# A change to a kernel

A Trainium2 kernel in raw Bass for eight cores. Each change is traced through the code before it is run; then its result is given, and at the end why.

## The inputs

The reference program's inputs, by name, type and shape, before any split over the cores:

~~~text
dense_ctx: float32 [1024, 16]
ids: int32 [1024, 39]
tbl_0: float32 [1000, 32]
tbl_1: float32 [1250, 32]
tbl_2: float32 [1000, 32]
tbl_3: float32 [1250, 32]
tbl_4: float32 [1000, 32]
tbl_5: float32 [1250, 32]
tbl_6: float32 [12500, 32]
tbl_7: float32 [1000, 32]
tbl_8: float32 [12500, 32]
tbl_9: float32 [12500, 32]
tbl_10: float32 [12500, 32]
tbl_11: float32 [125000, 32]
tbl_12: float32 [1250, 32]
tbl_13: float32 [1000, 32]
tbl_14: float32 [12500, 32]
tbl_15: float32 [125000, 32]
tbl_16: float32 [1250, 32]
tbl_17: float32 [1250, 32]
tbl_18: float32 [125000, 32]
tbl_19: float32 [12500, 32]
tbl_20: float32 [125000, 32]
tbl_21: float32 [125000, 32]
tbl_22: float32 [12500, 32]
tbl_23: float32 [12500, 32]
tbl_24: float32 [1250, 32]
tbl_25: float32 [1000, 32]
tbl_26: float32 [125000, 32]
tbl_27: float32 [12500, 32]
tbl_28: float32 [12500, 32]
tbl_29: float32 [12500, 32]
tbl_30: float32 [1000, 32]
tbl_31: float32 [1250, 32]
tbl_32: float32 [1000, 32]
tbl_33: float32 [1000, 32]
tbl_34: float32 [12500, 32]
tbl_35: float32 [1250, 32]
tbl_36: float32 [12500, 32]
tbl_37: float32 [1250, 32]
tbl_38: float32 [12500, 32]
W_top1: float32 [208, 512]
b_top1: float32 [512]
W_top2: float32 [512, 256]
b_top2: float32 [256]
W_top3: float32 [256, 1]
L0_rec_W1: float32 [1521, 128]
L0_rec_W2: float32 [2496, 128]
~~~

## The kernel

This version passes the check below. Lines that stand in the diff are not repeated here, as marked.

~~~python
from contextlib import ExitStack
import numpy as np
import concourse.bass as bass
from concourse import mybir
# ... lines 5 to 10 stand in the diff
B = B_ALL // CORES
K1, K2 = 128, 128
H = K1 // 2
DENSE = 16
TOP1, TOP2 = 512, 256
P = 128
Q = P // D
R = 4
BLOCK = Q * R
NBLK = B // BLOCK
NB = R * P
A = P // BLOCK
GATHERS = -(-F // A)
FPAD = GATHERS * A
PARTS = 3
PF = PARTS * FPAD
GROUPS = 3
GF = GROUPS * F
SHIFTS = [4, 3]
# ... lines 30 to 70 stand in the diff
            return ctx.enter_context(nc.sbuf_tensor(name, shape, dt))
        def pb(name, shape):
            return ctx.enter_context(nc.psum_tensor(name, shape, F32))
        def sem(name):
            return ctx.enter_context(nc.semaphore(name))
        ids_raw = sb("ids_raw", [P, NBLK + 1, GATHERS], mybir.dt.int32)
        idx = sb("idx", [P, NBLK, GATHERS], mybir.dt.int32)
# ... lines 78 to 135 stand in the diff
        parts_ready = sem("parts_ready")
        xt_in_psum = sem("xt_in_psum")
# ... lines 138 to 146 stand in the diff
        h1_turned = sem("h1_turned")
        h1_ready = sem("h1_ready")
# ... lines 149 to 370 stand in the diff
        def _(pe):
# ... lines 372 to 499 stand in the diff
    nc = bacc.Bacc("TRN2", target_bir_lowering=False, num_devices=1)
    per_core = [{} for _ in range(CORES)]
    def give(name, a, split=False):
        whole = None if split else np.ascontiguousarray(a)
        for core, arrays in enumerate(per_core):
            arrays[name] = np.ascontiguousarray(a[core]) if split else whole
        a = per_core[0][name]
        return nc.dram_tensor(name, a.shape, mybir.dt.from_np(a.dtype), kind="ExternalInput").ap()
    tables = [np.asarray(inputs[f"tbl_{f}"]) for f in range(F)]
    fields = np.minimum(np.arange(FPAD), F - 1)
    ids = np.asarray(inputs["ids"])[:, fields].reshape(CORES, NBLK, Q, R, GATHERS, A)
    ids = ids.transpose(0, 2, 3, 5, 1, 4).reshape(CORES, P, NBLK, GATHERS)
    start = np.concatenate([[0], np.cumsum([len(t) for t in tables])]).astype(np.int32)[fields]
    start = np.tile(start.reshape(GATHERS, A).T, (BLOCK, 1))
    ids = np.concatenate([ids, np.broadcast_to(start[None, :, None], (CORES, P, 1, GATHERS))], axis=2)
    w1 = np.asarray(inputs["L0_rec_W1"]).reshape(F, F, K1)
    forward = np.zeros((GF, CHUNKS, H), w1.dtype)
    mirrored = np.zeros((GF, CHUNKS, H), w1.dtype)
    for p in range(RIGHTS):
        for s in range(SHIFTS[p]):
            i, j = pair_fields(p, s)
            forward[:, chunk(s, p)], mirrored[:, chunk(s, p)] = w1[i, j, 0:H], w1[j, i, 0:H]
    forward[(GROUPS - 1) * F:, chunk(0, RIGHTS - 1)] = 0
    mirrored[(GROUPS - 1) * F:, chunk(0, RIGHTS - 1)] = 0
    w2 = np.asarray(inputs["L0_rec_W2"]).reshape(F, H, K2)
    w2_rows = np.zeros((P, I2, K2), w2.dtype)
    for odd in range(2):
        steps = len(range(odd, F, 2))
        w2_rows[odd * H:(odd + 1) * H, :steps] = w2[odd::2].transpose(1, 0, 2)
    kept = np.zeros((2, P, KEPT_STEPS, K1 - H), w1.dtype)
    for at, n, i in kept_places():
        kept[0, at:at + i + 1, n] = w1[i, :i + 1, H:]
        kept[1, at:at + i, n] = w1[:i, i, H:]
    out = nc.dram_tensor("out", (B, 1), F32, kind="ExternalOutput").ap()
    dlrm_tower(
        nc, give("ids", ids, split=True), give("table", np.concatenate(tables)),
        give("one_hot", one_hot()), give("identity", np.eye(P, dtype=np.float32)),
        give("w1_pairs", forward), give("w1_mirrored", mirrored),
        give("w1_kept", kept[0]), give("w1_kept_mirrored", kept[1]), give("w2", w2_rows),
        give("w_top1", np.asarray(inputs["W_top1"])),
        give("b_top1", np.asarray(inputs["b_top1"]).reshape(M1, P).T),
        give("w_top2", np.asarray(inputs["W_top2"]).reshape(M1, P, TOP2).transpose(1, 0, 2)),
        give("b_top2", np.asarray(inputs["b_top2"]).reshape(M2, P).T),
        give("w_top3", np.asarray(inputs["W_top3"]).reshape(M2, P).T),
        give("dense_t", np.asarray(inputs["dense_ctx"]).reshape(CORES, B, DENSE).transpose(0, 2, 1), split=True), out)
    results = run_bass_kernel_spmd(nc, per_core, core_ids=list(range(CORES))).results
    return np.concatenate([results[core]["out"] for core in range(CORES)], axis=0)
~~~

## The check

Each version is built for the chip and then run in the instruction-level simulator with its race detector on. The run must end, and the outputs must be finite and agree with the reference within bounds. A version can fail by a data race, a semaphore race, a deadlock, NaN or inf, wrong values, a read of memory that it has not written, or a refusal by the build. The simulator fills memory that was never written with NaN and refuses most reads of bytes that still belong to an earlier tile.

## Change 1, to the kernel above

~~~diff
--- before.py
+++ after.py
@@ -5,6 +5,7 @@
 from concourse.alu_op_type import AluOpType as ALU
 F32 = mybir.dt.float32
 BF16 = mybir.dt.bfloat16
+U16 = mybir.dt.uint16
 ACT = mybir.ActivationFunctionType
 CORES = 8
 B_ALL, F, D = 1024, 39, 32
@@ -30,41 +31,42 @@
 RIGHTS = len(SHIFTS)
 LEFTS = max(SHIFTS)
 CHUNKS = sum(SHIFTS)
-SHIFT_ROWS = 120
 HALF = NB // 2
 QF = Q * F
 GRAM = H + F
-DIAGS = 3
 RUNS = 2
 RRUN = R // RUNS
 I2 = -(-F // 2)
-LOW = D
-LOW_STEPS = LOW // 4
-HIGH_STEPS = -(-(F - LOW) // 2)
-KEPT_STEPS = LOW_STEPS + HIGH_STEPS
-KEPT_WAIT = 7
+KEPT_STEPS = I2
 M1, M2 = TOP1 // P, TOP2 // P
-EARLY = 2
 PIECES = [(0, GATHERS - 1), (GATHERS - 1, GATHERS)]
+UNITS = [(0, 1), (2, 3), (4, 5), (6,), (7,)]
+LEFT_BANKS = 3
+PROD_SLOTS = 4
+DIAGS = 4
+ONE = 0x3F80
+def unit_of(n):
+    return next(u for u, blocks in enumerate(UNITS) if n in blocks)
 def partners(s):
     return sum(s < n for n in SHIFTS)
 def chunk(s, p):
     return sum(partners(t) for t in range(s)) + p
+def shift_of(c):
+    return next(s for s in range(LEFTS) if c < chunk(s, partners(s)))
 def pair_fields(p, s):
     g, i = np.divmod(np.arange(GF), F)
     return (i + s) % F, (i + CHUNKS * g + sum(SHIFTS[:p + 1]) - 1) % F
 def kept_places():
-    low = [(LOW * (i % 4), i // 4, i) for i in range(LOW)]
-    high = [(H * ((i - LOW) % 2), LOW_STEPS + (i - LOW) // 2, i) for i in range(LOW, F)]
-    return low + high
+    return [(H * (i % 2), i // 2, i) for i in range(F)]
 def one_hot():
-    out = np.zeros((PF, 1 + RIGHTS, P), np.float32)
-    arrays = [np.arange(P) % F] + [pair_fields(p, 0)[1] for p in range(RIGHTS)]
+    out = np.zeros((P, LEFTS + RIGHTS + 1, P), np.uint16)
+    arrays = [pair_fields(0, s)[0] for s in range(LEFTS)] + [pair_fields(p, 0)[1] for p in range(RIGHTS)]
     for n, field in enumerate(arrays):
         for part in range(PARTS):
-            out[part * FPAD + field, n, np.arange(len(field))] = 1.0
+            out[part * FPAD + field, n, np.arange(GF)] = ONE
+    out[np.arange(P), LEFTS + RIGHTS, np.arange(P)] = ONE
     return out
-def dlrm_tower(nc, ids, table, one_hot_sel, identity, w1_pairs, w1_mirrored, w1_kept, w1_kept_mirrored,
+def dlrm_tower(nc, ids, table, one_hot_bits, identity, w1_pairs, w1_mirrored, w1_kept, w1_kept_mirrored,
                w2, w_top1, b_top1, w_top2, b_top2, w_top3, dense_t, out):
     with ExitStack() as ctx:
         def sb(name, shape, dt=F32):
@@ -78,58 +80,64 @@
         rows = sb("rows", [P, NBLK, GATHERS, D])
         xh = sb("xh", [P, NBLK, R, H + PF])
         xt = sb("xt", [PF, 2, NB], BF16)
-        left = sb("left", [P, 2, LEFTS, NB])
-        prod = sb("prod", [GF, 2, CHUNKS, NB])
-        h1t = sb("h1t", [P, 2, HALF])
+        right = sb("right", [P, 2, RIGHTS, NB])
+        prod = sb("prod", [GF, PROD_SLOTS, CHUNKS, NB])
+        h1t = sb("h1t", [P, 2, NB])
         xdiag = sb("xdiag", [P, DIAGS, R, Q, F])
         gh = sb("gh", [P, I2, NBLK, Q, R])
         gx = sb("gx", [P, KEPT_STEPS, NBLK, Q, R])
-        sel = sb("sel", [PF, 1 + RIGHTS, P], BF16)
+        bits = sb("bits", [P, LEFTS + RIGHTS + 1, P], U16)
         ident = sb("ident", [P, P])
-        ident_b = sb("ident_b", [P, P], BF16)
         w1s = sb("w1s", [GF, CHUNKS, H])
+        w1a = sb("w1a", [GF, CHUNKS, H])
+        w1b = sb("w1b", [GF, CHUNKS, H])
         w2s = sb("w2s", [P, I2, K2])
         w1k = sb("w1k", [P, KEPT_STEPS, K1 - H])
         w1k_a = sb("w1k_a", [P, KEPT_STEPS, K1 - H])
         w1k_b = sb("w1k_b", [P, KEPT_STEPS, K1 - H])
-        wt1a = sb("wt1a", [K2, TOP1])
-        wt1b = sb("wt1b", [H + DENSE, TOP1])
+        wt1_2 = sb("wt1_2", [K2, TOP1])
+        wt1_1 = sb("wt1_1", [P, TOP1])
+        wt1_d = sb("wt1_d", [DENSE, TOP1])
         wt2 = sb("wt2", [P, M1, TOP2])
         wt3 = sb("wt3", [P, M2])
         bt1 = sb("bt1", [P, M1])
         bt2 = sb("bt2", [P, M2])
-        z2 = sb("z2", [K2, B])
-        z1 = sb("z1", [H + DENSE, B])
+        dense = sb("dense", [DENSE, B])
+        z = sb("z", [P, 2, B])
         t1 = sb("t1", [P, M1, B])
         t2 = sb("t2", [P, M2, B])
         y = sb("y", [1, B])
-        sel_raw = sb("sel_raw", [PF, 1 + RIGHTS, P])
-        w1a = sb("w1a", [GF, CHUNKS, H])
-        w1b = sb("w1b", [GF, CHUNKS, H])
-        ps_right = pb("ps_right", [P, 2, RIGHTS, NB])
-        ps_main = pb("ps_main", [P, 2, NB])
-        ps_left = pb("ps_left", [P, NB])
+        ps_left = pb("ps_left", [P, LEFT_BANKS, NB])
+        ps_turn = pb("ps_turn", [P, NB])
+        ps_main = pb("ps_main", [P, NB])
+        ps_h1 = pb("ps_h1", [P, NB])
         ps_gram = pb("ps_gram", [P, NB])
-        ps_xt = ps_left[:].bitcast(BF16)[0:PF, 0:NB]
+        ps_z = pb("ps_z", [P, NB])
+        ps_xt = ps_turn[:].bitcast(BF16)[0:PF, 0:NB]
         high = xh[:].bitcast(BF16)[:, :, :, 2 * H + 1::2]
-        banks = ps_right[:].rearrange("p s r n -> p (s r) n")
-        NBANKS = 2 * RIGHTS
-        gram_banks = [ps_left, ps_gram]
-        def gram_of(k):
-            src = gram_banks[k][:, 0:RRUN * QF].rearrange("j (r q i) -> j i q r", r=RRUN, q=Q)
-            return src, slice(k * RRUN, (k + 1) * RRUN)
+        picks = bits[:].bitcast(BF16)
+        ident_b = picks[:, LEFTS + RIGHTS, :]
+        z2_at, z1_at = slice(0, B), slice(B, 2 * B)
+        top1_bank = [ps_left[:, m, 0:B] for m in range(LEFT_BANKS)] + [ps_main[:, 0:B]]
+        top2_bank = [ps_turn[:, 0:B], ps_gram[:, 0:B]]
+        def gram_bank(v):
+            return ps_gram if v % 2 == 0 else ps_h1
+        def gram_of(v):
+            src = gram_bank(v)[:, 0:RRUN * QF].rearrange("j (r q i) -> j i q r", r=RRUN, q=Q)
+            n, k = divmod(v, RUNS)
+            return src, n, slice(k * RRUN, (k + 1) * RRUN)
         ids_in = sem("ids_in")
-        consts_in = sem("consts_in")
+        bits_in = sem("bits_in")
+        w1_in = sem("w1_in")
+        ident_in = sem("ident_in")
         weights_in = sem("weights_in")
         idx_ready = sem("idx_ready")
         gathered = [[sem(f"gathered{n}_{piece}") for piece in range(len(PIECES))] for n in range(NBLK)]
         out_done = sem("out_done")
         diag_zeroed = sem("diag_zeroed")
-        sel_ready = sem("sel_ready")
-        ident_ready = sem("ident_ready")
+        gx_zeroed = sem("gx_zeroed")
         w1_added = sem("w1_added")
         w1_ready = sem("w1_ready")
-        gx_zeroed = sem("gx_zeroed")
         w1k_ready = sem("w1k_ready")
         x_turned = sem("x_turned")
         rest_ready = sem("rest_ready")
@@ -138,9 +146,8 @@
         xt_ready = sem("xt_ready")
         diag_ready = sem("diag_ready")
         left_in_psum = sem("left_in_psum")
-        left_ready = sem("left_ready")
-        shifted = [[sem(f"shifted{n}_{s}") for s in range(LEFTS)] for n in range(2)]
         right_in_psum = sem("right_in_psum")
+        right_ready = sem("right_ready")
         prod_ready = sem("prod_ready")
         prod_used = sem("prod_used")
         h1t_ready = sem("h1t_ready")
@@ -149,222 +156,229 @@
         gram_full = sem("gram_full")
         gh_ready = sem("gh_ready")
         gx_ready = sem("gx_ready")
-        bank_full = sem("bank_full")
-        bank_read = sem("bank_read")
+        z_full = sem("z_full")
+        z2_ready = sem("z2_ready")
+        z1_ready = sem("z1_ready")
+        top_full = sem("top_full")
+        by_act = sem("by_act")
+        by_dve = sem("by_dve")
+        y_ready = sem("y_ready")
         block = ctx.enter_context(nc.Block())
-        order = ([("sum2",), ("kept",)] + [("top1", m) for m in range(M1)] + [("top2", m) for m in range(M2)]
-                 + [("top3", 0)])
-        use = {what: n for n, what in enumerate(order)}
-        bank = {what: banks[:, n % NBANKS] for what, n in use.items()}
-        bank["kept",] = ps_main[:, NBLK % 2]
-        fourth = [slice(n * I2 // 4, (n + 1) * I2 // 4) for n in range(4)]
-        weights = [(w2s[:, fourth[0]], w2[:, fourth[0]]), (bt1[:], b_top1),
-                   (w2s[:, fourth[1]], w2[:, fourth[1]]), (bt2[:], b_top2),
-                   (w2s[:, fourth[2]], w2[:, fourth[2]]), (wt3[:], w_top3),
-                   (w2s[:, fourth[3]], w2[:, fourth[3]]), (z1[H:], dense_t),
-                   (w1k_a[:], w1_kept), (wt1b[0:H], w_top1[0:H]),
-                   (w1k_b[:], w1_kept_mirrored), (wt1b[H:], w_top1[H + K2:]),
-                   (wt1a[:], w_top1[H:H + K2]), (wt2[:], w_top2)]
-        PER_BLOCK = 2
+        weights = [(w2s[:], w2), (w1k_a[:], w1_kept), (w1k_b[:], w1_kept_mirrored),
+                   (wt2[:], w_top2), (wt1_2[:], w_top1[H:H + K2]),
+                   (wt1_1[0:H], w_top1[0:H]), (wt1_1[H:], w_top1[0:H]), (wt1_d[:], w_top1[H + K2:]),
+                   (dense[:], dense_t), (bt1[:], b_top1), (bt2[:], b_top2), (wt3[:], w_top3)]
+        W_ALL = 16 * len(weights)
+        PER_BLOCK = 3
         @block.sync
         def _(sp):
             sp.dma_start(ids_raw[:], ids).then_inc(ids_in, 16)
-            for dst, src in ((ident[:], identity), (sel_raw[:], one_hot_sel), (w1a[:], w1_pairs),
-                             (w1b[:], w1_mirrored)):
-                sp.dma_start(dst, src).then_inc(consts_in, 16)
-            for n in range(NBLK):
-                sp.wait_ge(left_ready, n + 1)
-                if n >= 2:
-                    sp.wait_ge(prod_ready, LEFTS * (n - 1))
-                for s in range(1, LEFTS):
-                    sp.dma_start(left[0:SHIFT_ROWS, n % 2, s], left[s:s + SHIFT_ROWS, n % 2, 0])\
-                      .then_inc(shifted[n % 2][s], 16)
+            sp.dma_start(bits[:], one_hot_bits).then_inc(bits_in, 16)
+            sp.dma_start(w1a[:], w1_pairs).then_inc(w1_in, 16)
+            sp.dma_start(w1b[:], w1_mirrored).then_inc(w1_in, 16)
+            sp.dma_start(ident[:], identity).then_inc(ident_in, 16)
+            for n in range(-(-len(weights) // PER_BLOCK)):
+                sp.wait_ge(prod_ready, LEFTS * (n + 1))
                 for dst, src in weights[PER_BLOCK * n:PER_BLOCK * (n + 1)]:
                     sp.dma_start(dst, src).then_inc(weights_in, 16)
         @block.gpsimd
         def _(pool):
+            def gather(n, g):
+                piece = next(k for k, (first, end) in enumerate(PIECES) if first <= g < end)
+                nc.gpsimd.indirect_dma_start(
+                    rows[:, n, g, :], None, table,
+                    bass.IndirectOffsetOnAxis(ap=idx[:, n, g:g + 1], axis=0)).then_inc(gathered[n][piece], 16)
+            def make_diag(n, q):
+                if q == 0:
+                    if n == 0:
+                        pool.wait_ge(diag_zeroed, 1)
+                    if n >= DIAGS:
+                        pool.wait_ge(gram_full, RUNS * (n - DIAGS + 1))
+                    pool.wait_ge(x_turned, len(PIECES) * (n + 1))
+                at = slice(q * D, (q + 1) * D)
+                done = nc.gpsimd.tensor_copy(xdiag[at, n % DIAGS, :, q, :], xh[at, n, :, H:GRAM])
+                if q == Q - 1:
+                    done.then_inc(diag_ready, 1)
             pool.wait_ge(idx_ready, 1)
             for n in range(NBLK):
-                for piece, (first, end) in enumerate(PIECES):
-                    for g in range(first, end):
-                        nc.gpsimd.indirect_dma_start(
-                            rows[:, n, g, :], None, table,
-                            bass.IndirectOffsetOnAxis(ap=idx[:, n, g:g + 1], axis=0)).then_inc(gathered[n][piece], 16)
+                for g in range(GATHERS):
+                    gather(n, g)
+                    if n >= 2 and g < Q:
+                        make_diag(n - 2, g)
+            for n in range(NBLK - 2, NBLK):
+                for q in range(Q):
+                    make_diag(n, q)
         @block.vector
         def _(dve):
             dve.wait_ge(ids_in, 16)
             nc.vector.tensor_tensor(idx[:], ids_raw[:, 0:NBLK], ids_raw[:, NBLK:].broadcast_to([P, NBLK, GATHERS]),
                                     ALU.add).then_inc(idx_ready, 1)
+            nc.vector.memset(gx[D:H], 0.0).then_inc(gx_zeroed, 1)
             nc.vector.memset(xdiag[:], 0.0).then_inc(diag_zeroed, 1)
-            nc.vector.memset(gx[D:H, LOW_STEPS:], 0.0).then_inc(gx_zeroed, 1)
-            dve.wait_ge(consts_in, 64)
+            dve.wait_ge(w1_in, 32)
             nc.vector.tensor_tensor(w1s[:], w1a[:], w1b[:], ALU.add).then_inc(w1_added, 1)
             dve.wait_ge(w1_added, 1)
             same = chunk(SHIFTS[0] - 1, 0)
             nc.vector.tensor_copy(w1s[0:F, same, :], w1a[0:F, same, :]).then_inc(w1_ready, 1)
-            def x_part(n, part, piece):
+            def x_part(part, piece):
                 first, end = PIECES[piece]
                 return slice(H + part * FPAD + first * A, H + part * FPAD + end * A)
             def high_half(n, part, piece):
-                at = x_part(n, part, piece)
+                at = x_part(part, piece)
                 return high[:, n, :, at.start - H:at.stop - H]
             def turn(n, piece):
                 first, end = PIECES[piece]
                 dve.wait_ge(gathered[n][piece], 16 * (end - first))
-                nc.vector.transpose(xh[:, n, :, x_part(n, 0, piece)].rearrange("p r (g a) -> p g r a", a=A),
+                nc.vector.transpose(xh[:, n, :, x_part(0, piece)].rearrange("p r (g a) -> p g r a", a=A),
                                     rows[:, n, first:end].rearrange("p g (r a) -> p g r a", a=A)).then_inc(x_turned, 1)
             def split_once(n, piece):
                 dve.wait_ge(x_turned, len(PIECES) * n + piece + 1)
-                nc.vector.tensor_tensor(xh[:, n, :, x_part(n, 1, piece)], xh[:, n, :, x_part(n, 0, piece)],
+                nc.vector.tensor_tensor(xh[:, n, :, x_part(1, piece)], xh[:, n, :, x_part(0, piece)],
                                         high_half(n, 0, piece), ALU.subtract).then_inc(rest_ready, 1)
             def split_twice(n, piece):
                 dve.wait_ge(rest_ready, len(PIECES) * n + piece + 1)
-                nc.vector.tensor_tensor(xh[:, n, :, x_part(n, 2, piece)], xh[:, n, :, x_part(n, 1, piece)],
+                nc.vector.tensor_tensor(xh[:, n, :, x_part(2, piece)], xh[:, n, :, x_part(1, piece)],
                                         high_half(n, 1, piece), ALU.subtract).then_inc(parts_ready, 1)
             def bring(n):
-                pieces = range(len(PIECES))
-                if n == 0:
-                    for piece in pieces:
-                        turn(n, piece)
-                        split_once(n, piece)
-                        split_twice(n, piece)
-                else:
-                    for piece in pieces:
-                        turn(n, piece)
-                    for piece in pieces:
-                        split_once(n, piece)
-                    for piece in pieces:
-                        split_twice(n, piece)
+                for piece in range(len(PIECES)):
+                    turn(n, piece)
+                    split_once(n, piece)
+                    split_twice(n, piece)
             def products(n, s):
+                dve.wait_ge(left_in_psum, LEFTS * n + s + 1)
                 if s == 0:
-                    dve.wait_ge(left_ready, n + 1)
-                    dve.wait_ge(right_in_psum, n + 1)
-                else:
-                    dve.wait_ge(shifted[n % 2][s], 16 * (n // 2 + 1))
-                if n >= 2:
-                    dve.wait_ge(prod_used, LEFTS * (n - 2) + s + 1)
+                    dve.wait_ge(right_ready, RIGHTS * (n + 1))
+                if n >= PROD_SLOTS:
+                    dve.wait_ge(prod_used, LEFTS * unit_of(n - PROD_SLOTS) + s + 1)
                 ps = partners(s)
-                nc.vector.tensor_tensor(prod[:, n % 2, chunk(s, 0):chunk(s, ps), :], ps_right[0:GF, n % 2, 0:ps, :],
-                                        left[0:GF, n % 2, s].unsqueeze(1).broadcast_to([GF, ps, NB]),
-                                        ALU.mult).then_inc(prod_ready, 1)
-            for n in range(-1, NBLK):
-                if 0 <= n:
-                    products(n, 0)
+                left = ps_left[0:GF, (LEFTS * n + s) % LEFT_BANKS]
+                nc.vector.tensor_tensor(prod[:, n % PROD_SLOTS, chunk(s, 0):chunk(s, ps), :],
+                                        left.unsqueeze(1).broadcast_to([GF, ps, NB]),
+                                        right[0:GF, n % 2, 0:ps, :], ALU.mult).then_inc(prod_ready, 1)
+            def move_gx(v):
+                dve.wait_ge(gram_full, v + 1)
+                src, n, r = gram_of(v)
+                for odd in range(2):
+                    steps = len(range(odd, F, 2))
+                    last = nc.vector.tensor_copy(gx[odd * H:odd * H + F, 0:steps, n, :, r], src[H:GRAM, odd::2])
+                last.then_inc(gx_ready, 1)
+            bring(0)
+            for n in range(NBLK):
+                products(n, 0)
+                products(n, 1)
                 if n + 1 < NBLK:
                     bring(n + 1)
-                if 0 <= n:
-                    for s in range(1, LEFTS):
-                        products(n, s)
-            dve.wait_ge(weights_in, 16 * len(weights))
-            nc.vector.tensor_tensor(w1k[:], w1k_a[:], w1k_b[:], ALU.add).then_inc(w1k_ready, 1)
-            for n, k in [(n, k) for n in (NBLK - 2, NBLK - 1) for k in range(RUNS)]:
-                dve.wait_ge(gram_full, RUNS * n + k + 1)
-                dve.wait_ge(gx_ready, RUNS * n + k)
-                src, r = gram_of(k)
-                for a in range(4):
-                    nc.vector.tensor_copy(gx[a * LOW:(a + 1) * LOW, 0:LOW_STEPS, n, :, r], src[H:H + LOW, a:LOW:4])
-                for odd in range(2):
-                    steps = len(range(LOW + odd, F, 2))
-                    last = nc.vector.tensor_copy(gx[odd * H:odd * H + F, LOW_STEPS:LOW_STEPS + steps, n, :, r],
-                                                 src[H:GRAM, LOW + odd::2])
-                last.then_inc(gx_ready, 1)
+                products(n, 2)
+                products(n, 3)
+                if n == NBLK - 2:
+                    dve.wait_ge(weights_in, W_ALL)
+                    nc.vector.tensor_tensor(w1k[:], w1k_a[:], w1k_b[:], ALU.add).then_inc(w1k_ready, 1)
+            move_gx(RUNS * (NBLK - 1))
+            move_gx(RUNS * (NBLK - 1) + 1)
+            dve.wait_ge(z_full, 1)
+            nc.vector.tensor_copy(z[:, 1, :], ps_z[:, z1_at]).then_inc(z1_ready, 1)
+            for full, dst, src, bias in ((2, t1[:, 1], top1_bank[1], bt1[:, 1:2]),
+                                         (4, t1[:, 3], top1_bank[3], bt1[:, 3:4]),
+                                         (6, t2[:, 1], top2_bank[1], bt2[:, 1:2])):
+                dve.wait_ge(top_full, full)
+                nc.vector.tensor_scalar(dst, src, bias, 0.0, op0=ALU.add, op1=ALU.max).then_inc(by_dve, 1)
         @block.scalar
         def _(act):
-            act.wait_ge(consts_in, 64)
-            nc.scalar.copy(ident_b[:], ident[:]).then_inc(ident_ready, 1)
-            nc.scalar.copy(sel[:], sel_raw[:]).then_inc(sel_ready, 1)
             def move_xt(n):
                 act.wait_ge(xt_in_psum, n + 1)
                 if n >= 2:
-                    act.wait_ge(right_in_psum, n - 1)
+                    act.wait_ge(left_in_psum, LEFTS * (n - 1))
                 nc.scalar.copy(xt[:, n % 2], ps_xt).then_inc(xt_ready, 1)
-            def move_left(n):
-                act.wait_ge(left_in_psum, n + 1)
+            def move_right(n, p):
+                act.wait_ge(right_in_psum, RIGHTS * n + p + 1)
                 if n >= 2:
-                    act.wait_ge(prod_ready, LEFTS * (n - 2) + 1)
-                    for s in range(1, LEFTS):
-                        act.wait_ge(shifted[n % 2][s], 16 * (n // 2))
-                nc.scalar.copy(left[:, n % 2, 0], ps_left[:]).then_inc(left_ready, 1)
-            def make_diag(n):
-                if n >= DIAGS:
-                    act.wait_ge(gram_full, RUNS * (n - DIAGS + 1))
-                if n == 0:
-                    act.wait_ge(diag_zeroed, 1)
-                act.wait_ge(x_turned, len(PIECES) * (n + 1))
-                for q in range(Q):
-                    at = slice(q * D, (q + 1) * D)
-                    done = nc.scalar.copy(xdiag[at, n % DIAGS, :, q, :], xh[at, n, :, H:GRAM])
-                done.then_inc(diag_ready, 1)
-            def move_h1t(n):
-                act.wait_ge(prod_used, LEFTS * (n + 1))
-                if n >= 2:
-                    act.wait_ge(h1_turned, n - 1)
-                nc.scalar.copy(h1t[:, n % 2, :], ps_main[:, n % 2, 0:HALF]).then_inc(h1t_ready, 1)
-            def move_h1(n):
-                act.wait_ge(h1_turned, n + 1)
-                dst = xh[:, n, :, 0:H].rearrange("p (b r) k -> p r b k", b=2)
-                nc.scalar.copy(dst, ps_main[:, n % 2, HALF:NB].rearrange("p (r b k) -> p r b k", r=R // 2, b=2))\
-                  .then_inc(h1_ready, 1)
-            def move_gh(n, k):
-                act.wait_ge(gram_full, RUNS * n + k + 1)
-                src, r = gram_of(k)
+                    act.wait_ge(prod_ready, LEFTS * (n - 1))
+                nc.scalar.copy(right[:, n % 2, p], ps_turn[:]).then_inc(right_ready, 1)
+            def move_h1t(u):
+                act.wait_ge(prod_used, LEFTS * (u + 1))
+                if u >= 2:
+                    act.wait_ge(h1_turned, u - 1)
+                cols = slice(0, HALF * len(UNITS[u]))
+                nc.scalar.copy(h1t[:, u % 2, cols], ps_main[:, cols]).then_inc(h1t_ready, 1)
+            def move_h1(u):
+                act.wait_ge(h1_turned, u + 1)
+                first = UNITS[u][0]
+                if len(UNITS[u]) == 2:
+                    dst = xh[:, first:first + 2, :, 0:H]
+                    src = ps_h1[:].rearrange("p (r n k) -> p n r k", r=R, n=2)
+                else:
+                    dst = xh[:, first, :, 0:H].rearrange("p (b r) k -> p r b k", b=2)
+                    src = ps_h1[:, 0:HALF].rearrange("p (r b k) -> p r b k", r=R // 2, b=2)
+                nc.scalar.copy(dst, src).then_inc(h1_ready, 1)
+            def move_gh(v):
+                act.wait_ge(gram_full, v + 1)
+                src, n, r = gram_of(v)
                 for odd in range(2):
                     steps = len(range(odd, F, 2))
                     last = nc.scalar.copy(gh[odd * H:(odd + 1) * H, 0:steps, n, :, r], src[0:H, odd::2])
                 last.then_inc(gh_ready, 1)
-            def move_gx(n, k):
-                if n == 0 and k == 0:
+            def move_gx(v):
+                if v == 0:
                     act.wait_ge(gx_zeroed, 1)
-                act.wait_ge(gram_full, RUNS * n + k + 1)
-                src, r = gram_of(k)
-                for a in range(4):
-                    nc.scalar.copy(gx[a * LOW:(a + 1) * LOW, 0:LOW_STEPS, n, :, r], src[H:H + LOW, a:LOW:4])
+                src, n, r = gram_of(v)
                 for odd in range(2):
-                    steps = len(range(LOW + odd, F, 2))
-                    last = nc.scalar.copy(gx[odd * H:odd * H + F, LOW_STEPS:LOW_STEPS + steps, n, :, r],
-                                          src[H:GRAM, LOW + odd::2])
+                    steps = len(range(odd, F, 2))
+                    last = nc.scalar.copy(gx[odd * H:odd * H + F, 0:steps, n, :, r], src[H:GRAM, odd::2])
                 last.then_inc(gx_ready, 1)
-            for n in range(-1, NBLK + 1):
-                gram_now = 0 <= n - 1
-                feed = n + 1 < NBLK
-                if gram_now:
-                    move_h1t(n - 1)
-                if feed:
+            def move_gram(n, k):
+                move_gh(RUNS * n + k)
+                move_gx(RUNS * n + k)
+            move_xt(0)
+            move_right(0, 0)
+            move_right(0, 1)
+            for n in range(NBLK - 2):
+                u = unit_of(n) - 1
+                if n % 2 == 0:
+                    if u >= 0:
+                        move_h1t(u)
                     move_xt(n + 1)
-                if n == NBLK:
-                    move_gh(n - 2, 0)
-                if 0 <= n - 2:
-                    move_gh(n - 2, 1)
-                if 0 <= n - 2 and n < NBLK:
-                    move_gx(n - 2, 1)
-                if feed:
-                    move_left(n + 1)
-                if gram_now:
-                    move_h1(n - 1)
-                if feed:
-                    make_diag(n + 1)
-                if gram_now and n != NBLK - 1:
-                    move_gh(n - 1, 0)
-                if gram_now and n < NBLK - 1:
-                    move_gx(n - 1, 0)
-            move_gh(NBLK - 1, 1)
-            act.wait_ge(bank_full, use["sum2",] + 1)
-            nc.scalar.copy(z2[:], bank["sum2",][:, 0:B]).then_inc(bank_read, 1)
-            act.wait_ge(bank_full, use["kept",] + 1)
-            for half in range(2):
-                last = nc.scalar.copy(z1[0:K1 - H, half * B // 2:(half + 1) * B // 2],
-                                      bank["kept",][half * H:(half + 1) * H, 0:B // 2])
-            last.then_inc(bank_read, 1)
-            act.wait_ge(weights_in, 16 * len(weights))
-            for stage, count, dst, bias in (("top1", M1, t1, bt1), ("top2", M2, t2, bt2)):
-                for m in range(count):
-                    act.wait_ge(bank_full, use[stage, m] + 1)
-                    nc.scalar.activation(dst[:, m, :], bank[stage, m][:, 0:B], ACT.Relu,
-                                         bias=bias[:, m:m + 1]).then_inc(bank_read, 1)
-            last = use["top3", 0]
-            act.wait_ge(bank_full, last + 1)
-            nc.scalar.copy(y[:], bank["top3", 0][0:1, 0:B]).then_inc(bank_read, 1)
-            act.wait_ge(bank_read, last + 1)
+                    if u >= 0:
+                        move_h1(u)
+                    move_right(n + 1, 0)
+                    if u >= 0:
+                        move_gram(n - 2, 0)
+                    move_right(n + 1, 1)
+                    if u >= 0:
+                        move_gram(n - 2, 1)
+                else:
+                    if n >= 3:
+                        move_gram(n - 2, 0)
+                        move_gram(n - 2, 1)
+                    move_xt(n + 1)
+                    move_right(n + 1, 0)
+                    move_right(n + 1, 1)
+            move_h1t(2)
+            move_h1(2)
+            move_gram(4, 0)
+            move_gram(4, 1)
+            move_gram(5, 0)
+            move_gram(5, 1)
+            move_xt(7)
+            move_right(7, 0)
+            move_right(7, 1)
+            move_h1t(3)
+            move_h1(3)
+            move_gram(6, 0)
+            move_gram(6, 1)
+            move_h1t(4)
+            move_h1(4)
+            move_gh(14)
+            move_gh(15)
+            act.wait_ge(z_full, 1)
+            nc.scalar.copy(z[:, 0, :], ps_z[:, z2_at]).then_inc(z2_ready, 1)
+            for full, dst, src, bias in ((1, t1[:, 0], top1_bank[0], bt1[:, 0:1]),
+                                         (3, t1[:, 2], top1_bank[2], bt1[:, 2:3]),
+                                         (5, t2[:, 0], top2_bank[0], bt2[:, 0:1])):
+                act.wait_ge(top_full, full)
+                nc.scalar.activation(dst, src, ACT.Relu, bias=bias).then_inc(by_act, 1)
+            act.wait_ge(top_full, 7)
+            nc.scalar.copy(y[:], ps_h1[0:1, 0:B]).then_inc(y_ready, 1)
+            act.wait_ge(y_ready, 1)
             act.dma_start(out.rearrange("b o -> o b"), y[:]).then_inc(out_done, 16)
             act.wait_ge(out_done, 16)
         @block.tensor
@@ -372,128 +386,186 @@
             def turn_x(n):
                 pe.wait_ge(parts_ready, len(PIECES) * (n + 1))
                 if n >= 1:
-                    pe.wait_ge(left_ready, n)
-                if n >= 3:
-                    pe.wait_ge(gh_ready, RUNS * (n - 3) + 1)
-                    pe.wait_ge(gx_ready, RUNS * (n - 3) + 1)
+                    pe.wait_ge(right_ready, RIGHTS * n)
                 for r in range(R):
-                    last = nc.tensor.transpose(ps_xt[:, r * P:(r + 1) * P], high[:, n, r], ident_b[:])
+                    last = nc.tensor.transpose(ps_xt[:, r * P:(r + 1) * P], high[:, n, r], ident_b)
                 last.then_inc(xt_in_psum, 1)
-            def spread(n):
+            def spread_right(n, p):
                 pe.wait_ge(xt_ready, n + 1)
-                nc.tensor.matmul(ps_left[:], sel[:, 0, :], xt[:, n % 2, :], start=True, stop=True)\
-                  .then_inc(left_in_psum, 1)
-                if n >= 2:
-                    pe.wait_ge(prod_ready, LEFTS * (n - 1))
-                for p in range(RIGHTS):
-                    last = nc.tensor.matmul(ps_right[:, n % 2, p, :], sel[:, 1 + p, :], xt[:, n % 2, :],
+                if p >= 1:
+                    pe.wait_ge(right_ready, RIGHTS * n + p)
+                nc.tensor.matmul(ps_turn[:], picks[0:PF, LEFTS + p, :], xt[:, n % 2, :], start=True, stop=True)\
+                  .then_inc(right_in_psum, 1)
+            def spread_left(n, s):
+                pe.wait_ge(xt_ready, n + 1)
+                at = LEFTS * n + s
+                if at >= LEFT_BANKS:
+                    pe.wait_ge(prod_ready, at - LEFT_BANKS + 1)
+                nc.tensor.matmul(ps_left[:, at % LEFT_BANKS], picks[0:PF, s, :], xt[:, n % 2, :],
+                                 start=True, stop=True).then_inc(left_in_psum, 1)
+            def contract(u, chunks):
+                blocks = UNITS[u]
+                for c in chunks:
+                    s = shift_of(c)
+                    if c == 0 and u == 0:
+                        pe.wait_ge(w1_ready, 1)
+                    if c == 0 and u >= 1:
+                        pe.wait_ge(h1t_ready, u)
+                    pe.wait_ge(prod_ready, LEFTS * blocks[-1] + s + 1)
+                    for half in range(2):
+                        if len(blocks) == 2:
+                            cols, x = slice(0, NB), prod[:, blocks[half] % PROD_SLOTS, c, :]
+                        else:
+                            cols = slice(0, HALF)
+                            x = prod[:, blocks[0] % PROD_SLOTS, c, half * HALF:(half + 1) * HALF]
+                        last = nc.tensor.matmul(ps_main[half * H:(half + 1) * H, cols], w1s[:, c, :], x,
+                                                start=(c == 0), stop=(c == CHUNKS - 1))
+                    if c == chunk(s, partners(s)) - 1:
+                        last.then_inc(prod_used, 1)
+            def turn_h1(u):
+                if u == 0:
+                    pe.wait_ge(ident_in, 16)
+                pe.wait_ge(h1t_ready, u + 1)
+                if u >= 1:
+                    pe.wait_ge(gh_ready, RUNS * (UNITS[u - 1][-1] + 1))
+                    pe.wait_ge(gx_ready, RUNS * (UNITS[u - 1][-1] + 1))
+                for r in range(R * len(UNITS[u]) // 2):
+                    at = slice(r * P, (r + 1) * P)
+                    last = nc.tensor.transpose(ps_h1[:, at], h1t[:, u % 2, at], ident[:])
+                last.then_inc(h1_turned, 1)
+            def grams(n, k):
+                v = RUNS * n + k
+                pe.wait_ge(h1_ready, unit_of(n) + 1)
+                pe.wait_ge(diag_ready, n + 1)
+                if v >= 2:
+                    pe.wait_ge(gh_ready, v - 1)
+                    pe.wait_ge(gx_ready, v - 1)
+                for i in range(RRUN):
+                    r = k * RRUN + i
+                    last = nc.tensor.matmul(gram_bank(v)[0:GRAM, i * QF:(i + 1) * QF], xh[:, n, r, 0:GRAM],
+                                            xdiag[:, n % DIAGS, r].rearrange("p q i -> p (q i)"),
                                             start=True, stop=True)
-                last.then_inc(right_in_psum, 1)
-            def contract(n, s):
-                if n == 0 and s == 0:
-                    pe.wait_ge(w1_ready, 1)
-                if n >= 2 and s == 0:
-                    pe.wait_ge(h1_ready, n - 1)
-                pe.wait_ge(prod_ready, LEFTS * n + s + 1)
-                for c in range(chunk(s, 0), chunk(s, partners(s))):
-                    for half in range(2):
-                        last = nc.tensor.matmul(ps_main[half * H:(half + 1) * H, n % 2, 0:HALF], w1s[:, c, :],
-                                                prod[:, n % 2, c, half * HALF:(half + 1) * HALF],
-                                                start=(c == 0), stop=(c == CHUNKS - 1))
-                last.then_inc(prod_used, 1)
-            def turn_h1(n):
-                pe.wait_ge(h1t_ready, n + 1)
-                for r in range(R // 2):
-                    at = slice(r * P, (r + 1) * P)
-                    last = nc.tensor.transpose(ps_main[:, n % 2, HALF:NB][:, at], h1t[:, n % 2, at], ident[:])
-                last.then_inc(h1_turned, 1)
-            def grams(n):
-                pe.wait_ge(h1_ready, n + 1)
-                pe.wait_ge(diag_ready, n + 1)
-                pe.wait_ge(left_ready, min(n + 3, NBLK))
-                for k in range(RUNS):
-                    if n >= 1:
-                        pe.wait_ge(gh_ready, RUNS * (n - 1) + k + 1)
-                        pe.wait_ge(gx_ready, RUNS * (n - 1) + k + 1)
-                    for i in range(RRUN):
-                        r = k * RRUN + i
-                        last = nc.tensor.matmul(gram_banks[k][0:GRAM, i * QF:(i + 1) * QF], xh[:, n, r, 0:GRAM],
-                                                xdiag[:, n % DIAGS, r].rearrange("p q i -> p (q i)"),
-                                                start=True, stop=True)
-                    last.then_inc(gram_full, 1)
-            def sum2():
-                pe.wait_ge(prod_ready, LEFTS * NBLK)
-                pe.wait_ge(weights_in, 16 * len(weights))
-                pe.wait_ge(gh_ready, RUNS * NBLK)
-                for n in range(I2):
+                last.then_inc(gram_full, 1)
+            def sum2(steps, first, end):
+                if steps.start == 0:
+                    pe.wait_ge(weights_in, W_ALL)
+                    pe.wait_ge(gh_ready, RUNS * end)
+                for n in steps:
                     of = slice(0, P if 2 * n + 1 < F else H)
-                    last = nc.tensor.matmul(bank["sum2",][:, 0:B], w2s[of, n, :],
-                                            gh[of, n].rearrange("k j q r -> k (j q r)"),
+                    last = nc.tensor.matmul(ps_z[:, first * BLOCK:end * BLOCK], w2s[of, n, :],
+                                            gh[of, n, first:end].rearrange("k j q r -> k (j q r)"),
                                             start=(n == 0), stop=(n == I2 - 1))
-                last.then_inc(bank_full, 1)
-            def kept(half, steps):
-                if half == 0:
-                    pe.wait_ge(weights_in, 16 * len(weights))
+                return last
+            def kept(steps):
+                if steps.start == 0:
                     pe.wait_ge(w1k_ready, 1)
-                    pe.wait_ge(h1_ready, NBLK - 1)
-                pe.wait_ge(gx_ready, RUNS * (half + 1) * NBLK // 2)
+                    pe.wait_ge(gx_ready, RUNS * NBLK)
                 for n in steps:
-                    of = slice(0, P if n < LOW_STEPS else F if n == KEPT_STEPS - 1 else H + F)
-                    last = nc.tensor.matmul(bank["kept",][half * H:(half + 1) * H, 0:B // 2], w1k[of, n, :],
-                                            gx[of, n, half * NBLK // 2:(half + 1) * NBLK // 2]
-                                            .rearrange("k j q r -> k (j q r)"),
-                                            start=(n == 0), stop=(n == KEPT_STEPS - 1))
-                if half == 1:
-                    last.then_inc(bank_full, 1)
-            def top(stage, outputs, operands):
-                for k, (x, weight, made_by) in enumerate(operands):
-                    pe.wait_ge(bank_read, use[made_by] + 1)
-                    for m in outputs:
-                        c = use[stage, m]
-                        if k == 0 and c - NBANKS >= 0:
-                            pe.wait_ge(bank_read, c - NBANKS + 1)
-                        w = weight(m)
-                        last = nc.tensor.matmul(bank[stage, m][0:w.shape[-1], 0:B], w, x[:],
-                                                start=(k == 0), stop=(k == len(operands) - 1))
-                        if k == len(operands) - 1:
-                            last.then_inc(bank_full, 1)
-            pe.wait_ge(ident_ready, 1)
-            pe.wait_ge(sel_ready, 1)
-            for n in range(-1, NBLK + 1):
-                main = 0 <= n < NBLK
-                feed = n + 1 < NBLK
-                gram_now = 0 <= n - 1
-                if main and n + 1 <= EARLY:
-                    contract(n, 0)
-                if feed:
-                    turn_x(n + 1)
-                if gram_now and n + 1 <= EARLY:
-                    turn_h1(n - 1)
-                if main and n + 1 > EARLY:
-                    contract(n, 0)
-                if feed:
-                    spread(n + 1)
-                if gram_now and n + 1 > EARLY:
-                    turn_h1(n - 1)
-                if n == NBLK:
-                    kept(0, range(KEPT_WAIT))
-                if main:
-                    contract(n, 1)
-                if gram_now and n != NBLK - 1:
-                    grams(n - 1)
-                if main:
-                    for s in range(2, LEFTS):
-                        contract(n, s)
-                if n == NBLK - 1:
-                    grams(n - 1)
-            kept(0, range(KEPT_WAIT, KEPT_STEPS))
-            sum2()
-            kept(1, range(KEPT_STEPS))
-            top("top1", range(M1), [(z2, lambda m: wt1a[:, m * P:(m + 1) * P], ("sum2",)),
-                                    (z1, lambda m: wt1b[:, m * P:(m + 1) * P], ("kept",))])
-            top("top2", range(M2), [(t1[:, k], lambda m, k=k: wt2[:, k, m * P:(m + 1) * P], ("top1", k))
-                                    for k in range(M1)])
-            top("top3", range(1), [(t2[:, k], lambda m, k=k: wt3[:, k:k + 1], ("top2", k)) for k in range(M2)])
+                    of = slice(0, F if n == KEPT_STEPS - 1 else H + F)
+                    half = slice(n % 2 * H, (n % 2 + 1) * H)
+                    nc.tensor.matmul(ps_z[half, z1_at], w1k[of, n, :], gx[of, n].rearrange("k j q r -> k (j q r)"),
+                                     start=(n < 2), stop=(n >= KEPT_STEPS - 2))
+            def columns(m):
+                return slice(m * P, (m + 1) * P)
+            pe.wait_ge(bits_in, 16)
+            turn_x(0)
+            spread_right(0, 0)
+            spread_left(0, 0)
+            spread_right(0, 1)
+            spread_left(0, 1)
+            spread_left(0, 2)
+            for n in range(NBLK - 2):
+                f = n + 1
+                u = unit_of(n)
+                if n % 2 == 0:
+                    if n >= 2:
+                        contract(u - 1, range(4, 5))
+                    spread_left(n, 3)
+                    if n >= 2:
+                        contract(u - 1, range(5, CHUNKS))
+                    turn_x(f)
+                    if n >= 2:
+                        turn_h1(u - 1)
+                    spread_right(f, 0)
+                    if n >= 2:
+                        grams(n - 2, 0)
+                    spread_left(f, 0)
+                    spread_right(f, 1)
+                    spread_left(f, 1)
+                    if n >= 2:
+                        grams(n - 2, 1)
+                    spread_left(f, 2)
+                else:
+                    if n >= 3:
+                        grams(n - 2, 0)
+                    spread_left(n, 3)
+                    contract(u, range(0, 2))
+                    if n >= 3:
+                        grams(n - 2, 1)
+                    contract(u, range(2, 3))
+                    turn_x(f)
+                    contract(u, range(3, 4))
+                    spread_right(f, 0)
+                    spread_left(f, 0)
+                    spread_right(f, 1)
+                    spread_left(f, 1)
+                    spread_left(f, 2)
+            contract(2, range(4, 5))
+            spread_left(6, 3)
+            contract(2, range(5, CHUNKS))
+            turn_h1(2)
+            grams(4, 0)
+            grams(4, 1)
+            contract(3, range(0, 2))
+            grams(5, 0)
+            grams(5, 1)
+            contract(3, range(2, 4))
+            turn_x(7)
+            sum2(range(0, 4), 0, 6)
+            spread_right(7, 0)
+            spread_left(7, 0)
+            contract(3, range(4, 6))
+            spread_right(7, 1)
+            spread_left(7, 1)
+            contract(3, range(6, CHUNKS))
+            spread_left(7, 2)
+            sum2(range(4, 8), 0, 6)
+            spread_left(7, 3)
+            turn_h1(3)
+            contract(4, range(0, 2))
+            grams(6, 0)
+            contract(4, range(2, 4))
+            grams(6, 1)
+            contract(4, range(4, 6))
+            sum2(range(8, 12), 0, 6)
+            contract(4, range(6, CHUNKS))
+            sum2(range(12, 14), 0, 6)
+            turn_h1(4)
+            sum2(range(14, 16), 0, 6)
+            grams(7, 0)
+            grams(7, 1)
+            sum2(range(16, I2), 0, 6)
+            for m in range(M1):
+                nc.tensor.matmul(top1_bank[m], wt1_d[:, columns(m)], dense[:], start=True, stop=False)
+            kept(range(0, KEPT_STEPS))
+            sum2(range(0, I2), 6, 8).then_inc(z_full, 1)
+            pe.wait_ge(z1_ready, 1)
+            pe.wait_ge(z2_ready, 1)
+            for m in range(M1):
+                nc.tensor.matmul(top1_bank[m], wt1_1[:, columns(m)], z[:, 1, :], start=False, stop=False)
+                nc.tensor.matmul(top1_bank[m], wt1_2[:, columns(m)], z[:, 0, :], start=False, stop=True)\
+                  .then_inc(top_full, 1)
+            for k in range(M1):
+                pe.wait_ge(by_act if k % 2 == 0 else by_dve, k // 2 + 1)
+                for m in range(M2):
+                    last = nc.tensor.matmul(top2_bank[m], wt2[:, k, columns(m)], t1[:, k], start=(k == 0),
+                                            stop=(k == M1 - 1))
+                    if k == M1 - 1:
+                        last.then_inc(top_full, 1)
+            for k in range(M2):
+                pe.wait_ge(by_act if k == 0 else by_dve, 3)
+                last = nc.tensor.matmul(ps_h1[0:1, 0:B], wt3[:, k:k + 1], t2[:, k], start=(k == 0), stop=(k == M2 - 1))
+            last.then_inc(top_full, 1)
 def kernel(**inputs):
     from concourse import bacc
     from concourse.bass_utils import run_bass_kernel_spmd
~~~

### Trace

1. The diff, hunk by hunk.
 - Constants: U16 and ONE are added. UNITS pairs blocks (0,1), (2,3), (4,5), then 6, then 7. LEFT_BANKS=3, PROD_SLOTS=4, DIAGS=4, KEPT_STEPS=20.
 - `one_hot` becomes uint16 bit patterns [128,7,128].
 - SBUF: `left` goes and `right` comes; `prod` has 4 slots; `h1t` has 512 columns; `bits`, `wt1_*`, `dense` and `z` are new.
 - PSUM: `ps_left` takes 3 banks; `ps_turn`, `ps_main`, `ps_h1`, `ps_gram` and `ps_z` take one each.
 - Semaphores: `z_full`, `z1_ready`, `z2_ready`, `top_full`, `by_act`, `by_dve` and others are new; `bank_full`, `bank_read` and `shifted` go.
 - SP: weights follow products. Pool: gathers interleave with diagonal copies.
 - DVE: products read `ps_left`; late `move_gx`; part of the top layers. ACT and PE: new schedules and tail.

2. Space. PSUM is 3+5 = 8 banks of 8. SBUF per partition is about 179456 bytes: prod 57344, xh 23552, the three w1k arrays 15360, the rest smaller. The limit is about 208 KiB, so it fits.

3. Selectors. 0x3F80 is bf16 1.0. Left array s holds `(i+s)%F`, the field that the removed partition shift gave. The identity is `picks[:, 6]`. `pe.wait_ge(bits_in, 16)` precedes every use. Columns 117 to 127 of the left and right arrays are zero and written by the DMA. This closes.

4. Does a left bank get overwritten early? `spread_left` has at=4n+s, bank at%3, and waits `prod_ready >= at-2`. At (0,3): at=3, bank 0, wait 1, product (0,0). At (3,0): at=12, wait 10, product (2,1). At (7,3): at=31, wait 29, product (7,0). Each names the bank's last reader. A product has one PSUM input and one SBUF input, which is legal.

5. `ps_turn`. `turn_x(n)` waits `right_ready >= 2n`; `spread_right(n,0)` waits `xt_ready >= n+1`; p=1 waits `right_ready >= 2n+1`. For n=7 these are 14, 8 and 15. Slots of `right` are guarded by `prod_ready >= 4(n-1)`, slots of `xt` by `left_in_psum >= 4(n-1)`. All close.

6. `prod` slots. Product (4,s) waits `prod_used >= s+1`; products (6,s) and (7,s) wait 4+s+1. `contract` increments at c=1,3,5,6. Unit 0 reaches 4 in PE trip n=2, before product (4,3) needs it. In `ps_main` the two halves are partitions 0-63 and 64-127, different quadrants, so their start flags do not disturb each other. The next unit waits `h1t_ready >= u`.

7. h1 layout. For a pair, transposed columns are (block, k) and the copy uses `(r n k)`. For a single, half b holds r=2b and 2b+1, and the copy uses `(b r)`. Both match. `ps_h1` is shared with odd Grams. `turn_h1(1)` waits gh and gx at 4, `turn_h1(3)` at 12, `turn_h1(4)` at 14. Odd Grams wait `h1_ready`, and grams v waits v-1, so run v-2 has left its bank.

8. Pool. Four diagonal copies precede one increment, on q=3. Can cores 0-5 still be writing? The Trainium skill's GPSIMD page says that completion needs all eight cores, idle ones included, and each core is FIFO; the next instruction is not held, but a semaphore waiter is. The reader is PE, behind `diag_ready`. Slot reuse: make_diag(4) waits `gram_full >= 2`, make_diag(7) waits 8. These close.

9. Can the schedules lock? Trip n=2: PE runs contract 4, spread_left(2,3), contract 5-6, turn_x(3), turn_h1(0), spread_right(3,0), grams(0,0). ACT runs h1t(0), xt(3), h1(0), right(3,0), gram(0,0), right(3,1), gram(0,1). Each ACT wait is met by an earlier PE item or, for `prod_ready >= 8` and `gx_zeroed`, by DVE. Pool at n=7 waits `gram_full >= 4` before most gathers of block 7; PE reaches 4 in trip 3. Tail: `sum2(range(0,4),0,6)` waits `gh_ready >= 12`; ACT gives it before move_xt(7), after grams(5,1). SP waits at most `prod_ready >= 16`. `turn_h1(3)` follows spread_left(7,3), whose wait of 29 is met by DVE once the weights have landed. No cycle appears.

10. `gx_ready` has two producers. ACT makes 1 to 14, DVE 15 and 16. `turn_h1(4)` waits 14 before grams(7,0), and DVE waits `gram_full >= 15`, so the increments are ordered. The memset of `gx[D:H]` precedes through `gx_zeroed`. Runs 14 and 15 are read by ACT (partitions 0-63) and DVE (64-102) at once: different quadrants, which may overlap.

11. `ps_z` accumulation. Columns 0:96 finish at `sum2(range(16, I2),0,6)`. `kept` then starts each half at n=0 and n=1 in columns 128:256; clearing bits leaves the finished data. `sum2(range(0, I2),6,8)` starts after kept ends. The values are right; `wt1_1` holds the same 64 rows twice, so the two halves add. Row gaps in gx are zero, and step 19 reads only 0:39.

12. Who reads `ps_z`? ACT: `act.wait_ge(z_full, 1)` then `nc.scalar.copy(z[:, 0, :], ps_z[:, z2_at])`. DVE: `dve.wait_ge(z_full, 1)` then `tensor_copy(z[:, 1, :], ps_z[:, z1_at])`. The columns are 0:128 and 128:256, bytes 0-511 and 512-1023 of one 2 KiB bank, each on all 128 partitions. Is there an order? ACT earlier waits on Grams 14 and 15, DVE likewise; neither waits for the other's copy. `z1_ready` and `z2_ready` are waited on only by PE. By the Trainium skill's PSUM page, any two engines on one bank and quadrant collide, ScalarE read against VectorE read included and disjoint columns included. Here all four quadrants are shared and one increment releases both. This does not close.

13. Remaining tail. Top1 opens groups in four separate banks after `prod_ready` 32 and `h1t_ready` 5. `top_full` is 1-4, then 5 and 6, then 7; ACT takes 1, 3, 5 and 7, DVE 2, 4 and 6, in distinct banks. `ps_gram` and `ps_h1` are free after gh and gx reach 16. The biases are behind PE's weight wait. No fault.

14. Weighing. Slots, counts, layouts and deadlock all close. The one open fault is step 12: two simultaneous reads of one PSUM bank with the same release and no edge between them, which is a bank conflict. Its doubt is that both are reads at disjoint bytes, so a detector that compares only bytes and writes would be silent and the values would be right. The forecast is a bank conflict at the two `ps_z` copies.

Verdict before the run: it fails with a data race (chance of passing: 38 in 100).

### Result

The version failed with a data race.

~~~text
RaceCondition: Serialization hazard (Pool instruction with Q7 core 2 reading SBUF partitions 32-47 then Pool instruction with Q7 core 0 reading SBUF partitions 32-47): the earlier instruction completes at semaphore $108 >= 64 and engine Pool has only waited for $108 >= 0 when the current instruction issues; two Q7 cores both reading, or both writing, the same 16 SBUF partitions at the same time can corrupt data and hang the Pool engine (seen on trn2 hardware). Make the Pool engine wait for the earlier instruction's completion before it issues the current one.
Earlier instruction:
I-102 :  PL DMACopy out=[dt.float32@rows_set+256:[[1280, 128], [1, 32]]] in=[dt.float32@table_set:[[32, 946500], [1, 32]], dt.int32@idx_set+8:[[40, 128], [1, 1]], R[Pool_last_index_100]] queue=qPoolDynamic mode=Copy oob_is_err=True cce_op=AluOpType.bypass single_packet=False ant_dge_precooked=False  update:S[gathered1_0]+=16
Current instruction:
I-115 :  PL TensorCopy out=[dt.float32@xdiag_set+79911:[[2496, 32], [156, 4], [1, 39]]] in=[dt.float32@xh_set+188480:[[5888, 32], [184, 4], [1, 39]]] 
~~~

## Trying a fix

The message names I-102, gather(1,3): idx offset 8 = 5 + 3, count 64 its fourth increment on gathered1_0. It reads idx from partition 0, so core 2 reads partitions 32-47. I-115 is make_diag(0,1): 188480 = 32 * 5888 + H. Its operand starts at partition 32, so core 0 reads 32-47. The change put the diagonal copies on Pool beside the gathers; x_turned for block 0 orders only block 0's gathers. Copies q=2 and q=3 have the same slip, as have gathers issued behind them. The repair must keep each core on its own partitions: every Pool instruction starts at partition 0, and a mask selects the q rows. Waiting in both directions would also do, but stalls the interleaving. Step 12's unordered reads of one ps_z bank are a like overlap, closed by a z1_ready wait.

~~~diff
--- before.py
+++ after.py
@@ -85,4 +85,5 @@
         h1t = sb("h1t", [P, 2, NB])
         xdiag = sb("xdiag", [P, DIAGS, R, Q, F])
+        own = sb("own", [P, Q, F])
         gh = sb("gh", [P, I2, NBLK, Q, R])
         gx = sb("gx", [P, KEPT_STEPS, NBLK, Q, R])
@@ -192,10 +193,10 @@
                 if q == 0:
                     if n == 0:
-                        pool.wait_ge(diag_zeroed, 1)
+                        pool.wait_ge(diag_zeroed, 2)
                     if n >= DIAGS:
                         pool.wait_ge(gram_full, RUNS * (n - DIAGS + 1))
                     pool.wait_ge(x_turned, len(PIECES) * (n + 1))
-                at = slice(q * D, (q + 1) * D)
-                done = nc.gpsimd.tensor_copy(xdiag[at, n % DIAGS, :, q, :], xh[at, n, :, H:GRAM])
+                done = nc.gpsimd.tensor_tensor(xdiag[:, n % DIAGS, :, q, :], xh[:, n, :, H:GRAM],
+                                               own[:, q].unsqueeze(1).broadcast_to([P, R, F]), ALU.mult)
                 if q == Q - 1:
                     done.then_inc(diag_ready, 1)
@@ -215,5 +216,9 @@
                                     ALU.add).then_inc(idx_ready, 1)
             nc.vector.memset(gx[D:H], 0.0).then_inc(gx_zeroed, 1)
-            nc.vector.memset(xdiag[:], 0.0).then_inc(diag_zeroed, 1)
+            nc.vector.memset(own[:], 0.0).then_inc(diag_zeroed, 1)
+            dve.wait_ge(diag_zeroed, 1)
+            for q in range(Q):
+                last = nc.vector.memset(own[q * D:(q + 1) * D, q], 1.0)
+            last.then_inc(diag_zeroed, 1)
             dve.wait_ge(w1_in, 32)
             nc.vector.tensor_tensor(w1s[:], w1a[:], w1b[:], ALU.add).then_inc(w1_added, 1)
@@ -371,4 +376,5 @@
             move_gh(15)
             act.wait_ge(z_full, 1)
+            act.wait_ge(z1_ready, 1)
             nc.scalar.copy(z[:, 0, :], ps_z[:, z2_at]).then_inc(z2_ready, 1)
             for full, dst, src, bias in ((1, t1[:, 0], top1_bank[0], bt1[:, 0:1]),
~~~

Core k now serves partitions 16k to 16k+15 in gathers and products alike. Multiplying finite rows by 1 or 0 gives the same diagonal, and the four products write every column of a slot, so its memset can go. The mask adds 624 bytes per partition; diag_zeroed reaches 2 without Pool. ACT's z1_ready wait depends only on z_full and DVE, so no cycle arises. The remaining risk is another fault, which the early stop hid, in the long new schedule. Chance of passing: 77 in 100.

The patched version passed the check.

The run confirms that the mask products clear the Pool report and keep the diagonals right; the patched version was not run on a chip. The patch cures the fault and keeps the copies interleaved on Pool, though each product now covers all 128 partitions. The `act.wait_ge(z1_ready, 1)` line gives up the overlap of the two `ps_z` reads. No run tested it alone, so its need under the check is not proven. The printed lines show no further place to mend.

## Why change 1 failed

The deciding rule comes from the message: two Q7 cores must not both read, or both write, the same 16 partitions at once. That the DMA and the copy touch different tensors does not help: the hazard goes by the 16 partitions, and since cores are counted from each operand's start partition, two different cores reach them.

Before the change, Pool held only the gathers and ACT copied the diagonals, which protected these lines.

A chip is at risk too: the message reports possible corrupted data and a Pool hang, seen on trn2.

The trace in hindsight. The verdict was right, but by a wrong cause: step 12's `ps_z` reads are not the reported pair.

Step 8 missed the real one. Its question "Can cores 0-5 still be writing?" rests on a false mapping: each 32-partition copy uses cores 0 and 1, counted from its start. "These close" holds for the PE reader and slot reuse, which were all it tested; the neighbouring gathers were never tested. Step 14's "The one open fault is step 12" is therefore false.

Step 2's "about 179456 bytes" recounts to 179828; it still fits.

Step 12's collision is real by the PSUM page, but the failing run stopped earlier. The patched version orders the two reads by `z1_ready`, so neither run settles whether the detector would report it.

To carry over. When a Pool instruction joins others on the Pool queue, indirect DMAs included, and their operands start at different partitions, map each operand's Q7 cores from its own start partition. Where two different cores would read, or write, the same 16 partitions, require a completion wait or an explicit drain between the two, start every operand at the same partition so that each core keeps its own, or move one of the two off Pool.
